# Re-staging the first projection one group further ahead in the tensor pipeline, with matching input prefetch and token-store offsets and a different PSUM bank for the routing ranks

A Trainium2 kernel in raw Bass, reviewed for correctness before it was run.

## The reference

~~~python
import numpy as np
import jax
import jax.numpy as jnp
def _softmax(x, axis=-1):
    return jax.nn.softmax(x, axis=axis)
def _gelu(x):
    return jax.nn.gelu(x, approximate=True)
def _silu(x):
    return jax.nn.silu(x)
def _sigmoid(x):
    return jax.nn.sigmoid(x)
def _layernorm(x, axis=-1, eps=1e-05):
    m = jnp.mean(x, axis=axis, keepdims=True)
    v = jnp.var(x, axis=axis, keepdims=True)
    return (x - m) / jnp.sqrt(v + eps)
def _scatter_add(tgt, idx, src, axis=0):
    return tgt.at[idx].add(src)
def _segment_sum(src, seg, n):
    return jax.ops.segment_sum(src, seg, n)
kernel_name = 'mk_audio_tower_d1_tok_audfeat512_r4_f1a555'
def setup_inputs(seed: int=0):
    np.random.seed(seed)
    _w = jnp.asarray
    def _rec_inputs():
        import jax
        import jax.numpy as jnp
        _rk = jax.random.key(seed)
        x = -0.000124254 + 0.999853 * jax.random.normal(jax.random.fold_in(_rk, 1), (64, 375, 128), jnp.float32)
        return x
    x = _rec_inputs()
    def _L0_tok_setup():
        import jax, jax.numpy as jnp
        import numpy as np
        CONTEXT_LEN = 3
        SUBSAMPLING = 3
        key = jax.random.key(seed)
        k1, k2, k3 = jax.random.split(key, 3)
        mb, T, D = (64, 250, 128)
        out_dim = 128
        inp = jax.random.normal(k1, (mb, T, D), dtype=jnp.float32)
        weight = jax.random.normal(k2, (out_dim, D * CONTEXT_LEN), dtype=jnp.float32) * 0.02
        bias = jax.random.normal(k3, (out_dim,), dtype=jnp.float32) * 0.02
        return {'input': inp, 'weight': weight, 'bias': bias}
    _L0_tok_all = _L0_tok_setup()
    _L0_tok_in = {k: v for k, v in _L0_tok_all.items() if k in ('weight', 'bias')}
    del _L0_tok_all
    def _L0_attn_setup():
        import jax, jax.numpy as jnp
        import numpy as np
        B, T, C = (4, 1024, 128)
        def _rope_tables(T, C):
            pos = jnp.arange(T - 1, -1, -1, dtype=jnp.float32)
            dim = jnp.arange(C // 2, dtype=jnp.float32)
            angle = pos[:, None] * dim[None, :]
            return (jnp.cos(angle), jnp.sin(angle))
        def _rotate(z, cos, sin):
            Bz, Tz, Cz = z.shape
            zp = z.reshape(Bz, Tz, Cz // 2, 2)
            z0, z1 = (zp[..., 0], zp[..., 1])
            r0 = cos * z0 - sin * z1
            r1 = sin * z0 + cos * z1
            return jnp.stack([r0, r1], axis=-1).reshape(Bz, Tz, Cz)
        key = jax.random.key(seed)
        ks = jax.random.split(key, 9)
        s = 0.02
        inp = {'x': jax.random.normal(ks[0], (B, T, C), dtype=jnp.float32), 'Wk': jax.random.normal(ks[1], (C, C), dtype=jnp.float32) * s, 'bk': jax.random.normal(ks[2], (C,), dtype=jnp.float32) * s, 'Wq': jax.random.normal(ks[3], (C, C), dtype=jnp.float32) * s, 'bq': jax.random.normal(ks[4], (C,), dtype=jnp.float32) * s, 'Wv': jax.random.normal(ks[5], (C, C), dtype=jnp.float32) * s, 'bv': jax.random.normal(ks[6], (C,), dtype=jnp.float32) * s, 'Wp': jax.random.normal(ks[7], (C, C), dtype=jnp.float32) * s, 'bp': jax.random.normal(ks[8], (C,), dtype=jnp.float32) * s}
        return inp
    _L0_attn_all = _L0_attn_setup()
    _L0_attn_in = {k: v for k, v in _L0_attn_all.items() if k in ('Wk', 'bk', 'Wq', 'bq', 'Wv', 'bv', 'Wp', 'bp')}
    del _L0_attn_all
    def _L0_ffn_setup():
        import jax, jax.numpy as jnp
        import numpy as np
        B, S, D, F, E, NS, K = (2, 512, 128, 512, 8, 2, 2)
        key = jax.random.key(seed)
        ks = jax.random.split(key, 6)
        scale = 0.02
        def p(k, shape):
            return jax.random.normal(k, shape, jnp.float32) * scale
        return {'x': jax.random.normal(ks[0], (B, S, D), jnp.float32), 'gate_w': p(ks[1], (E, D)), 'gate_b': jnp.zeros((E,), jnp.float32), 'sw1': p(ks[2], (NS, F, D)), 'sb1': jnp.zeros((NS, F), jnp.float32), 'sw2': p(ks[3], (NS, D, F)), 'sb2': jnp.zeros((NS, D), jnp.float32), 'rw1': p(ks[4], (E, F, D)), 'rb1': jnp.zeros((E, F), jnp.float32), 'rw2': p(ks[5], (E, D, F)), 'rb2': jnp.zeros((E, D), jnp.float32)}
    _L0_ffn_all = _L0_ffn_setup()
    _L0_ffn_in = {k: v for k, v in _L0_ffn_all.items() if k in ('gate_w', 'gate_b', 'sw1', 'sb1', 'sw2', 'sb2', 'rw1', 'rb1', 'rw2', 'rb2')}
    del _L0_ffn_all
    return {'x': x, 'L0_tok_weight': _L0_tok_in['weight'], 'L0_tok_bias': _L0_tok_in['bias'], 'L0_attn_Wk': _L0_attn_in['Wk'], 'L0_attn_bk': _L0_attn_in['bk'], 'L0_attn_Wq': _L0_attn_in['Wq'], 'L0_attn_bq': _L0_attn_in['bq'], 'L0_attn_Wv': _L0_attn_in['Wv'], 'L0_attn_bv': _L0_attn_in['bv'], 'L0_attn_Wp': _L0_attn_in['Wp'], 'L0_attn_bp': _L0_attn_in['bp'], 'L0_ffn_gate_w': _L0_ffn_in['gate_w'], 'L0_ffn_gate_b': _L0_ffn_in['gate_b'], 'L0_ffn_sw1': _L0_ffn_in['sw1'], 'L0_ffn_sb1': _L0_ffn_in['sb1'], 'L0_ffn_sw2': _L0_ffn_in['sw2'], 'L0_ffn_sb2': _L0_ffn_in['sb2'], 'L0_ffn_rw1': _L0_ffn_in['rw1'], 'L0_ffn_rb1': _L0_ffn_in['rb1'], 'L0_ffn_rw2': _L0_ffn_in['rw2'], 'L0_ffn_rb2': _L0_ffn_in['rb2']}
def reference(x, L0_tok_weight, L0_tok_bias, L0_attn_Wk, L0_attn_bk, L0_attn_Wq, L0_attn_bq, L0_attn_Wv, L0_attn_bv, L0_attn_Wp, L0_attn_bp, L0_ffn_gate_w, L0_ffn_gate_b, L0_ffn_sw1, L0_ffn_sb1, L0_ffn_sw2, L0_ffn_sb2, L0_ffn_rw1, L0_ffn_rb1, L0_ffn_rw2, L0_ffn_rb2):
    import jax
    import jax.numpy as jnp
    def _L0_tok_ref(input, weight, bias):
        import jax, jax.numpy as jnp
        import numpy as np
        CONTEXT_LEN = 3
        SUBSAMPLING = 3
        mb, T, D = input.shape
        l = CONTEXT_LEN
        N = T - l + 1
        spliced = jnp.concatenate([input[:, i:i + N, :] for i in range(l)], axis=-1)
        if SUBSAMPLING > 1:
            spliced = spliced[:, ::SUBSAMPLING, :]
        return jnp.einsum('bnk,ok->bno', spliced, weight) + bias
    def _L0_attn_ref(x, Wk, bk, Wq, bq, Wv, bv, Wp, bp):
        import jax, jax.numpy as jnp
        import numpy as np
        B, T, C = (4, 1024, 128)
        def _rope_tables(T, C):
            pos = jnp.arange(T - 1, -1, -1, dtype=jnp.float32)
            dim = jnp.arange(C // 2, dtype=jnp.float32)
            angle = pos[:, None] * dim[None, :]
            return (jnp.cos(angle), jnp.sin(angle))
        def _rotate(z, cos, sin):
            Bz, Tz, Cz = z.shape
            zp = z.reshape(Bz, Tz, Cz // 2, 2)
            z0, z1 = (zp[..., 0], zp[..., 1])
            r0 = cos * z0 - sin * z1
            r1 = sin * z0 + cos * z1
            return jnp.stack([r0, r1], axis=-1).reshape(Bz, Tz, Cz)
        Bx, Tx, Cx = x.shape
        k = x @ Wk + bk
        q = x @ Wq + bq
        v = x @ Wv + bv
        cos, sin = _rope_tables(Tx, Cx)
        k = _rotate(k, cos, sin)
        q = _rotate(q, cos, sin)
        wei = jnp.einsum('btc,bsc->bts', k, q) * Cx ** (-0.5)
        mask = jnp.tril(jnp.ones((Tx, Tx), dtype=bool))
        wei = jnp.where(mask, wei, -jnp.inf)
        wei = jax.nn.softplus(wei)
        out = wei @ v
        out = out @ Wp + bp
        return out
    def _L0_ffn_ref(x, gate_w, gate_b, sw1, sb1, sw2, sb2, rw1, rb1, rw2, rb2):
        import jax, jax.numpy as jnp
        import numpy as np
        B, S, D, F, E, NS, K = (2, 512, 128, 512, 8, 2, 2)
        b, s, d = x.shape
        t = x.reshape(-1, d)
        T = t.shape[0]
        hs = jax.nn.gelu(jnp.einsum('td,nfd->ntf', t, sw1) + sb1[:, None, :], approximate=False)
        shared = jnp.einsum('ntf,ndf->td', hs, sw2) + sb2.sum(axis=0)
        logits = t @ gate_w.T + gate_b
        probs = jax.nn.softmax(logits, axis=-1)
        top_v, top_i = jax.lax.top_k(probs, K)
        cw = jnp.zeros_like(probs).at[jnp.arange(T)[:, None], top_i].add(top_v)
        hr = jax.nn.gelu(jnp.einsum('td,efd->etf', t, rw1) + rb1[:, None, :], approximate=False)
        oe = jnp.einsum('etf,edf->etd', hr, rw2) + rb2[:, None, :]
        routed = jnp.einsum('etd,te->td', oe, cw)
        return (shared + routed).reshape(b, s, d)
    h = _L0_tok_ref(x, L0_tok_weight, L0_tok_bias)
    h = h + _L0_attn_ref(_layernorm(h, axis=-1), L0_attn_Wk, L0_attn_bk, L0_attn_Wq, L0_attn_bq, L0_attn_Wv, L0_attn_bv, L0_attn_Wp, L0_attn_bp)
    h = h + _L0_ffn_ref(_layernorm(h, axis=-1), L0_ffn_gate_w, L0_ffn_gate_b, L0_ffn_sw1, L0_ffn_sb1, L0_ffn_sw2, L0_ffn_sb2, L0_ffn_rw1, L0_ffn_rb1, L0_ffn_rw2, L0_ffn_rb2)
    return h
_drawn_inputs = setup_inputs
def setup_inputs(seed=0):
    import zlib
    import numpy as np
    out = dict(_drawn_inputs(seed))
    spreads = {'L0_ffn_gate_b': (0.0, 0.1),
     'L0_ffn_sb1': (0.0, 0.1),
     'L0_ffn_sb2': (0.0, 0.1),
     'L0_ffn_rb1': (0.0, 0.8),
     'L0_ffn_rb2': (0.0, 0.1)}
    factors = {'L0_attn_Wk': 3.109,
     'L0_attn_bk': 8.0,
     'L0_attn_Wq': 3.102,
     'L0_attn_bq': 8.0,
     'L0_ffn_rw1': 2.691}
    for name, (base, spread) in spreads.items():
        noise = np.random.default_rng([zlib.crc32(name.encode()), seed]).standard_normal(out[name].shape)
        drawn = base * np.exp(spread * noise) if base else spread * noise
        out[name] = jnp.asarray(drawn.astype(out[name].dtype))
    for name, factor in factors.items():
        out[name] = (out[name] * factor).astype(out[name].dtype)
    return out
~~~

## The kernel before

This version passed the check below.

Parts that the change does not touch are left out, as marked.

~~~python
from contextlib import ExitStack
import concourse.bass as bass
from concourse import mybir
F32 = mybir.dt.float32
F16 = mybir.dt.float16
BF16 = mybir.dt.bfloat16
I32 = mybir.dt.int32
ALU = mybir.AluOpType
ACT = mybir.ActivationFunctionType
X = mybir.AxisListType.X
ABSMAX = bass.bass_isa.ReduceOp.max
P = 128
B = 64
T = 125
CTX = 3
D = 128
E = 8
NS = 2
NE = E + NS
F = 512
FC = F // P
TOP = 2
EPS = 1e-5
GROUP = 4
NG = B // GROUP
GT = GROUP * T
TILE = 256
SUB = TILE // P
HALVES = 2
HB = B // HALVES
HG = NG // HALVES
SLOTS_USED = HB * T * TOP
HTILES = (SLOTS_USED + E * (TILE - 1)) // TILE
HTILES += HTILES % 2
NTILES = HALVES * HTILES
SLOTS = NTILES * TILE
MAXT = -(-HB * T // TILE)
SJ = B // 2
SJA = 4
WCOLS = NE * F
WSTEP = WCOLS // HG
TOPBITS = 0x7F800000
SCATTERS_PER_STEP = 1
ZROWS = 2
EXP_LN_TABLE = 6
GELU_TABLE = 10
LIFT = 2.0 ** 14
LEAST = 2.0 ** -40
def build(nc, d, out):
    x_tok = nc.dram_tensor("x_tok", [B * T, 2 * D], F16).ap()
    x_slots = nc.dram_tensor("x_slots", [SLOTS, 2 * D], F16).ap()
    y_slots = nc.dram_tensor("y_slots", [SLOTS, D], F32).ap()
    with ExitStack() as ctx:
        def sb(name, shape, dt):
            return ctx.enter_context(nc.sbuf_tensor(name, shape, dt))
        def psum(name, shape, dt):
            return ctx.enter_context(nc.psum_tensor(name, shape, dt))
        def sem(name):
            return ctx.enter_context(nc.semaphore(name))
        pre_ps = psum("pre_ps", [P, 2, 2, 512], F32)
        xp_ps = psum("xp_ps", [P, 2, 512], F32)
        y_ps = psum("y_ps", [P, 2, 512], F32)
        q_ps, qs_ps = pre_ps[:, 0, 0, :], pre_ps[:, 0, 1, :]
        k_ps, ks_ps = pre_ps[:, 1, 0, :], pre_ps[:, 1, 1, :]
        v_ps, wp_ps = q_ps, qs_ps
        s_ps, t1_ps = xp_ps[:, 0, :], xp_ps[:, 1, :]
        lg_ps = t1_ps
        t2_ps, h_ps = y_ps[:, 0, :], y_ps[:, 1, :]
        pv_ps = t2_ps
        wt = sb("wt", [P, CTX, D], F32)
        wmat = sb("wmat", [P, 6, D], F32)
        rope = sb("rope", [P, 4, T], F32)
        colb = sb("colb", [P, 4], F32)
        rowb = sb("rowb", [P, 5, D], F32)
        gateb = sb("gateb", [P, E], F32)
        ident = sb("ident", [P, P], F32)
        identh = sb("identh", [P, P], F16)
        maskl = sb("maskl", [P, 2, P], BF16)
        tri = sb("tri", [P, 2, P], BF16)
        counts_const = sb("counts_const", [P, MAXT + HTILES + E], F32)
        tile_steps = counts_const[:, 0:MAXT]
        tile_ids = counts_const[:, MAXT:MAXT + HTILES]
        prefer_low = counts_const[:, MAXT + HTILES:]
        gatew = sb("gatew", [P, E], F32)
        b1 = sb("b1", [P, NE * FC], F32)
        b2 = sb("b2", [P, E, D], F32)
        epsc = sb("epsc", [P, 2, GROUP], F32)
        ones64 = sb("ones64", [P, B], F32)
        zeros = sb("zeros", [P, ZROWS * 2 * D], F16)
        w32 = sb("w32", [P, 2, WCOLS], F32)
        whi = sb("whi", [P, 2, WCOLS], F16)
        wlo = sb("wlo", [P, 2, WCOLS], F16)
        gsplit = sb("gsplit", [P, 2, E], F16)
        mx = sb("mx", [P, 4], F32)
        mxall = sb("mxall", [P, 4], F32)
        pw = sb("pw", [P, 4], F32)
        up = sb("up", [P, 4], F32)
        down = sb("down", [P, 4], F32)
        yscale = sb("yscale", [P, 1], F32)
        flow = sb("flow", [P, 16 * 512], F32)
        taken = [0]
        def carve(n):
            taken[0] += n
            assert taken[0] <= 16 * 512
            return flow[:, taken[0] - n:taken[0]]
        x_in = carve(CTX * GT).rearrange("p (c n) -> p c n", c=CTX)
        h_all = sb("h_all", [P, B, D], F32)
        st1 = sb("st1", [P, GROUP, 6], F32)
        mv1 = sb("mv1", [P, GROUP, 2], F32)
        rs1 = sb("rs1", [P, GROUP], F32)
        ve1 = sb("ve1", [P, GROUP], F32)
        ln = carve(GROUP * D).rearrange("p (b n) -> p b n", b=GROUP)
        ln_t = carve(GT)
        rparts = carve(4 * GT).rearrange("p (a n) -> p a n", a=4)
        q_t = carve(GT)
        k_t = carve(GT)
        v_tok = carve(GROUP * D).rearrange("p (b n) -> p b n", b=GROUP)
        sp = carve(GT)
        wei = carve(GT)
# ... lines 120 to 127 left out
        logits = sb("logits", [P, B, E], F32)
        chosen = sb("chosen", [P, HB * E], BF16)
        rvec = sb("rvec", [P, 4, HB], F32)
        gatev = sb("gatev", [P, TOP, B], F32)
# ... lines 132 to 172 left out
        s_h_mm = sem("h_products")
        s_h = sem("h_stored")
        s_st1a, s_st1, s_ve1, s_rs1, s_ln = (sem(n) for n in ("ln1_stats", "ln1_moments", "ln1_var_eps", "ln1_rstd", "ln1_done"))
        s_t1, s_lnt = sem("ln1_transposed"), sem("ln1_t_stored")
# ... lines 177 to 181 left out
        s_xhi, s_xlo, s_xtok, s_hb2 = (sem(n) for n in ("x_high", "x_low", "x_tok_stored", "h2_plus_b2"))
        s_t2, s_xt, s_lg_mm, s_lg = (sem(n) for n in ("x_transposed", "x_t_stored", "gate_products", "logits_stored"))
        s_whi, s_wlo = sem("w_high"), sem("w_low")
        s_r = sem("routing_chain")
# ... lines 186 to 217 left out
        def upto(n):
            return min(n, NG) if isinstance(n, int) else n
        def pipeline(eng, stages, midway):
            stages = [(s[0], s[1], s[2] if len(s) > 2 else range(NG)) for s in stages]
            first = min(r.start - lag for _, lag, r in stages)
            last = max(r.stop - 1 - lag for _, lag, r in stages)
            lo = max(-lag for _, lag, _ in stages) + 1
            hi = min(NG - lag for _, lag, _ in stages)
            mid = HG + 1
            def step(i, where):
                for stage, lag, r in stages:
                    if where + lag in r:
                        stage(i + lag)
            for i in range(first, lo):
                step(i, i)
            with eng.Fori(lo, mid - 1) as i:
                step(i, lo)
            step(mid - 1, mid - 1)
            midway()
            with eng.Fori(mid, hi) as i:
                step(i, mid)
            for i in range(hi, last + 1):
                step(i, i)
        N_SETUP = 15
        segments = [("shared", SJA, 0), ("routed", NTILES // 2, 0), ("shared", SJ - SJA, SJA)]
        def run_units(eng, step, unroll=1):
            starts = [sum(pairs for _, pairs, _ in segments[:m]) for m in range(len(segments))]
            total = starts[-1] + segments[-1][1]
            def at(p):
                def pair(k):
# ... lines 248 to 252 left out
            def step_in_loop(kind, i, c, local):
                step(i * unroll + c, lambda k: (kind, i * unroll + (local + k)), i, c)
            p = -2
            for (kind, pairs, first), start in zip(segments, starts):
                while p < start + 2:
                    step(p, at(p), 0, p)
                    p += 1
                turns = (pairs - 4) // unroll
                if turns > 0:
                    with eng.Fori(0, turns) as i:
                        for c in range(start + 2, start + 2 + unroll):
                            step_in_loop(kind, i, c, c - start + first)
                    p += turns * unroll
            while p < total:
                step(p, at(p), 0, p)
                p += 1
        def experts_of(engine, n, lo, hi):
            _, values = nc.values_load_multi_w_load_instructions(
                tile_ex[0:1, bass.ds(n + 2, 1), lo:hi].rearrange("p n k -> p (n k)"), engines=[engine],
                min_val=0, max_val=E - 1,
                skip_runtime_bounds_check_because="a count of passed boundaries between E experts is at most E - 1")
            return values
        @block.sync
        def _(sp_eng):
            eng = sp_eng
            loads = [(wt[:], d["wt"]), (rowb[:], d["rowb"]), (ident[:], d["ident"]), (wmat[:], d["wmat"]),
                     (rope[:], d["rope"]), (colb[:], d["colb"]), (maskl[:], d["maskl"]), (identh[:], d["identh"]),
                     (gateb[:], d["gateb"]), (gatew[:], d["gatew"]), (tri[:], d["tri"]),
                     (counts_const[:], d["counts"]), (b1[:, 0:E * FC], d["rb1"]), (b1[:, E * FC:], d["sb1"]),
                     (b2[:], d["rb2"])]
            assert len(loads) == N_SETUP
            x_d = d["x"]
            def load_x(g):
                done(eng, s_h_mm, g)
                eng.dma_start(x_in, x_d[:, :, bass.ds(g * GT, GT)]).then_inc(s_x, 16)
            def store_x_tok(g):
                done_apart(eng, s_xlo, g + 1)
                eng.dma_start(x_tok[bass.ds(g * GT, GT), :].rearrange("(b t) n -> t b n", t=T),
                              xsplit[0:T].rearrange("p b h n -> p b (h n)")).then_inc(s_xtok, 16)
            for n, (dst, src) in enumerate(loads):
                eng.dma_start(dst, src).then_inc(s_setup, 16)
                if n == 1:
                    load_x(0)
            eng.dma_start(w32[:, 0, 0:E * F], d["rw1"]).then_inc(s_w32, 16)
            eng.dma_start(w32[:, 0, E * F:], d["sw1"]).then_inc(s_w32, 16)
            eng.dma_start(w32[:, 1, 0:E * F], d["rw2"]).then_inc(s_w32, 16)
            eng.dma_start(w32[:, 1, E * F:], d["sw2"]).then_inc(s_w32, 16)
            eng.wait_ge(s_const, 3)
            rows = SLOTS // P // ZROWS
            eng.dma_start(x_slots.rearrange("(p a r) n -> p a (r n)", p=P, a=rows),
                          zeros[:].rearrange("p (a n) -> p a n", a=1).to_broadcast([P, rows, ZROWS * 2 * D])
                          ).then_inc(s_zero, 16)
            for g in range(1, 3):
                load_x(g)
            with eng.Fori(3, HG + 3) as g:
                load_x(g)
                store_x_tok(g - 3)
            def load_rows(dst, h):
                eng.wait_ge(s_xtok, 16 * HG * (h + 1))
                eng.dma_start(dst[0:T], x_tok[h * HB * T:(h + 1) * HB * T, :].rearrange("(b t) n -> t b n", t=T)
                              ).then_inc(s_rows[h], 16)
            load_x(HG + 3)
            eng.wait_ge(s_wlo, HG)
            load_rows(rows_a, 0)
            store_x_tok(HG)
            with eng.Fori(HG + 4, NG) as g:
                load_x(g)
                store_x_tok(g - 3)
            for g in range(NG - 3, NG):
                store_x_tok(g)
            load_rows(rows_b, 1)
            def wait_scattered(h):
                for par in range(2):
                    eng.wait_ge(s_scat[par], 16 * TOP * HB // 2 * (h + 1))
            def load_tile(n, par):
                done_apart(eng, s_xp[par], n)
                eng.dma_start(xr_in[:, par], x_slots[bass.ds((n * 2 + par) * TILE, TILE), :]
                              .rearrange("(s p) n -> p s n", p=P)).then_inc(s_xr[par], 16)
            def store_tile(n, par):
                done_apart(eng, s_yr[par], n + 1)
                eng.dma_start(y_slots[bass.ds((n * 2 + par) * TILE, TILE), :]
                              .rearrange("(s p) n -> p s n", p=P), y_out[:, par]).then_inc(s_yst[par], 16)
            wait_scattered(0)
            for n in range(3):
                for par in range(2):
                    load_tile(n, par)
            with eng.Fori(3, HTILES // 2) as n:
                for par in range(2):
                    load_tile(n, par)
                    store_tile(n - 3, par)
            wait_scattered(1)
            with eng.Fori(HTILES // 2, NTILES // 2) as n:
                for par in range(2):
                    load_tile(n, par)
                    store_tile(n - 3, par)
            for n in range(NTILES // 2 - 3, NTILES // 2):
                for par in range(2):
                    store_tile(n, par)
            with eng.Fori(0, NG // 2) as n:
                for par in range(2):
                    g = n * 2 + par
                    done_apart(eng, s_comb[par], n + 1)
                    eng.dma_start(out[bass.ds(g * GROUP, GROUP)].rearrange("b t n -> t b n"),
                                  h_all[0:T, bass.ds(g * GROUP, GROUP), :]).then_inc(s_out, 16)
            eng.wait_ge(s_out, 16 * NG)
            eng.wait_ge(s_zero, 16)
        @block.gpsimd
        def _(pool):
            eng = pool
            nc.gpsimd.memset(epsc[:, 0], EPS)
            nc.gpsimd.memset(epsc[:, 1], -0.5)
            nc.gpsimd.memset(ones64[:], 1.0).then_inc(s_const, 1)
            nc.gpsimd.memset(zeros[:], 0.0).then_inc(s_const, 2)
            eng.wait_ge(s_const, 3)
            eng.wait_ge(s_mx, 4)
            nc.gpsimd.partition_all_reduce(mxall[:], mx[:], P, ABSMAX).then_inc(s_mxall, 1)
            def rstd1(g):
                done(eng, s_st1, g + 1)
                nc.gpsimd.tensor_tensor(ve1[0:T], mv1[0:T, :, 1], epsc[0:T, 0], ALU.add).then_inc(s_ve1, 1)
# ... lines 372 to 422 left out
            def scatter_some(i):
                for m in range(per_step):
                    scatter((i - (HG + 1)) * per_step + (1 + m))
            steps = range(HG + 1, NG + 1)
            pipeline(eng, [(rstd2, -1), (rstd1, 2), (rope_add, 1), (add_b2, -1), (add_bp, 2), (scatter_some, 0, steps)], start_scatter)
            with eng.Fori(1 + len(steps) * per_step, HB // 2) as n:
                scatter(n)
            scatter_half[0] = 1
            eng.wait_ge(s_routed, 2)
            eng.wait_ge(s_rows[1], 16)
            with eng.Fori(HB // 2, B // 2) as n:
                scatter(n)
            for par in range(2):
                eng.wait_ge(s_yst[par], 16 * NTILES // 2)
            for par in range(2):
                gather(0, par)
            with eng.Fori(1, NG // 2) as n:
                for par in range(2):
                    gather(n, par)
        @block.tensor
        def _(pe):
            eng = pe
            def h_mm(g):
                done(eng, s_h, g)
                done(eng, s_x, g + 1, 16)
                for b in range(GROUP):
                    for c in range(CTX):
                        last = nc.tensor.matmul(h_ps[0:T, b * D:(b + 1) * D], x_in[:, c, b * T:(b + 1) * T], wt[:, c, :],
                                                start=(c == 0), stop=(c == CTX - 1))
                last.then_inc(s_h_mm, 1)
            def t1(g):
                done(eng, s_lg, g - 2)
                done(eng, s_lnt, g)
                done(eng, s_ln, g + 1)
                for b in range(GROUP):
                    last = nc.tensor.transpose(t1_ps[:, b * T:(b + 1) * T], ln[0:T, b, :], ident[0:T, 0:T])
                last.then_inc(s_t1, 1)
            def qk(g):
                done(eng, s_v, g)
                done(eng, s_h2, g - 1)
                done(eng, s_rp, g)
                done(eng, s_lnt, g + 1)
                for n, dst in enumerate((q_ps, qs_ps, k_ps, ks_ps)):
                    last = nc.tensor.matmul(dst[:, 0:GT], wmat[:, n, :], ln_t, start=True, stop=True)
                last.then_inc(s_qk, 1)
            def v_mm(g):
                done(eng, s_rp, g + 1)
                for b in range(GROUP):
                    last = nc.tensor.matmul(v_ps[0:T, b * D:(b + 1) * D], ln_t[:, b * T:(b + 1) * T], wmat[:, 4, :],
                                            start=True, stop=True)
                last.then_inc(s_v_mm, 1)
            def s_mm(g):
                done(eng, s_wei, g)
                done(eng, s_rope, g + 1)
                nc.tensor.matmul(s_ps[0:T, 0:GT], maskl[0:T, 0, 0:T],
                                 maskl[0:T, 1:2, 0:T].to_broadcast([T, GROUP, T]), start=True, stop=False)
                for b in range(GROUP):
                    c = slice(b * T, (b + 1) * T)
                    last = nc.tensor.matmul(s_ps[0:T, c], q_t[:, c], k_t[:, c], start=False, stop=(b == GROUP - 1))
                last.then_inc(s_s, 1)
            def pv(g):
                done(eng, s_xt, g - 1)
                done(eng, s_v, g + 1)
                done(eng, s_wei, g + 1)
                for b in range(GROUP):
                    c = slice(b * T, (b + 1) * T)
                    last = nc.tensor.matmul(pv_ps[:, c], v_tok[0:T, b, :], wei[0:T, c], start=True, stop=True)
                last.then_inc(s_pv, 1)
            def wp(g):
                done(eng, s_rp, upto(g + 2))
                done(eng, s_att, g + 1)
                for b in range(GROUP):
                    last = nc.tensor.matmul(wp_ps[0:T, b * D:(b + 1) * D], att_t[:, b * T:(b + 1) * T], wmat[:, 5, :],
                                            start=True, stop=True)
                last.then_inc(s_wp, 1)
            t2_h = t2_ps.bitcast(F16)
            def t2(g):
                done(eng, s_att, upto(g + 2))
                done(eng, s_xlo, g + 1)
                for h in range(2):
                    for b in range(GROUP):
                        c = h * 512 + b * P
                        last = nc.tensor.transpose(t2_h[:, c:c + T], xsplit[0:T, b, h, :], identh[0:T, 0:T])
                last.then_inc(s_t2, 1)
            def lg(g):
                done(eng, s_lnt, upto(g + 3))
                done(eng, s_gs, 2)
                done(eng, s_xt, g + 1)
                for b in range(GROUP):
                    xh = xt_all[:, 0, bass.ds(g * GT + b * T, T)]
                    xl = xt_all[:, 1, bass.ds(g * GT + b * T, T)]
                    dst = lg_ps[0:T, b * E:(b + 1) * E]
                    nc.tensor.matmul(dst, xh, gsplit[:, 0], start=True, stop=False)
                    nc.tensor.matmul(dst, xh, gsplit[:, 1], start=False, stop=False)
                    last = nc.tensor.matmul(dst, xl, gsplit[:, 0], start=False, stop=True)
                last.then_inc(s_lg_mm, 1)
            def ranks(h):
                eng.wait_ge(s_chosen, h + 1)
                eng.wait_ge(s_h, (HG + 3, NG)[h])
                for n in range(2):
                    last = nc.tensor.matmul(h_ps[0:T, n * HB * E:(n + 1) * HB * E], tri[0:T, n, 0:T], chosen[0:T], start=True, stop=True)
                last.then_inc(s_rank, 1)
                eng.wait_ge(s_rank_read, h + 1)
            eng.wait_ge(s_setup, 16 * N_SETUP)
            pipeline(eng, [(s_mm, 0), (h_mm, 2), (t1, 1), (qk, 1), (pv, 0), (v_mm, 1), (wp, 0), (t2, -1), (lg, -1)], lambda: ranks(0))
            ranks(1)
            w8 = [w[:, :, :].bitcast(mybir.dt.uint8) for w in (whi, wlo)]
            def part(w, k, col, f):
                return w8[w][:, k, bass.ds(col * 2 + f * 2 * P, 2 * P)].bitcast(F16)
            def unit_up(u, par, x_hi, x_lo, n, col):
                done(eng, s_gelu, u - 1)
                for f in range(FC):
                    dst = pre_ps[:, par, f // 2, (f % 2) * TILE:(f % 2) * TILE + n]
                    hi, lo = part(0, 0, col, f), part(1, 0, col, f)
                    nc.tensor.matmul(dst, hi, x_hi, start=True, stop=False)
                    nc.tensor.matmul(dst, hi, x_lo, start=False, stop=False)
                    last = nc.tensor.matmul(dst, lo, x_hi, start=False, stop=True)
                    if f % 2:
                        last.then_inc(s_pre[f // 2], 1)
            def unit_down(u, par, m, dsts, col, first, final):
                done(eng, s_hlo, u + 1)
                for t in range(2):
                    for f in range(FC):
                        h = hhi[:, par, f, t * m:(t + 1) * m]
                        l = hlo[:, par, f, t * m:(t + 1) * m]
                        hi, lo = part(0, 1, col, f), part(1, 1, col, f)
                        nc.tensor.matmul(dsts[t], h, hi, start=first and f == 0, stop=False)
                        nc.tensor.matmul(dsts[t], h, lo, start=False, stop=False)
                        last = nc.tensor.matmul(dsts[t], l, hi, start=False, stop=final and f == FC - 1)
                last.then_inc(s_y_mm, 1)
            xp_h = [xp_ps[:, p, :].bitcast(F16) for p in range(2)]
            def transpose_tile(n, par):
                done(eng, s_xrt[par], n)
                done(eng, s_xr[par], n + 1, 16)
                for h in range(2):
                    for s in range(SUB):
                        c = h * TILE + s * P
                        last = nc.tensor.transpose(xp_h[par][:, c:c + P], xr_in[:, par, s, h * D:(h + 1) * D], identh[:])
                last.then_inc(s_xp[par], 1)
            def up_step(u, kind, n, par, expert):
                if kind == "shared":
                    cols = bass.ds(n * 2 * T, 2 * T)
                    unit_up(u, par, xt_all[:, 0, cols], xt_all[:, 1, cols], 2 * T, (E + par) * F)
                if kind == "routed":
                    done(eng, s_xrt[par], n + 1)
                    unit_up(u, par, xr_t[:, par, 0], xr_t[:, par, 1], TILE, expert * F)
            def down_step(u, kind, n, par, expert):
                if kind == "shared":
                    if par == 0:
                        done(eng, s_ysh, n)
                        if isinstance(n, int) and n == SJA:
                            for p in range(2):
                                eng.wait_ge(s_yr[p], NTILES // 2)
                    unit_down(u, par, T, [y_ps[0:T, t, 0:D] for t in range(2)], (E + par) * F, par == 0, par == 1)
                if kind == "routed":
                    if isinstance(n, int) and n == 0:
                        eng.wait_ge(s_ysh, SJA)
                    done(eng, s_yr[par], n)
                    unit_down(u, par, P, [y_ps[:, par, s * D:(s + 1) * D] for s in range(SUB)], expert * F, True, True)
            def pe_step(p, pair, i, c):
                (kind0, n0), (kind1, n1), (kind2, n2) = pair(0), pair(1), pair(2)
# ... lines 584 to 587 left out
                for par in range(2):
# ... lines 589 to 593 left out
                    else:
                        up_step(p * 2 + 4, kind2, n2, 0, experts[3])
            eng.wait_ge(s_wlo, HG)
            eng.wait_ge(s_xt, NG)
            eng.wait_ge(s_routed, 2)
            run_units(eng, pe_step)
        @block.scalar
        def _(act):
# ... lines 602 to 617 left out
            def att_out(g):
                done(eng, s_wp, g)
                done(eng, s_pv, g + 1)
                nc.scalar.activation(att_t, pv_ps[:, 0:GT], ACT.Copy).then_inc(s_att, 1)
            def x_t_out(g):
                done_apart(eng, s_t2, g + 1)
                nc.scalar.activation(
                    xt_all[:, :, bass.ds(g * GT, GT)].rearrange("p h (b t) -> p h b t", b=GROUP),
                    t2_ps.bitcast(F16).rearrange("p (h b t) -> p h b t", h=2, b=GROUP)[:, :, :, 0:T], ACT.Copy).then_inc(s_xt, 1)
            def logits_out(g):
                done_apart(eng, s_lg_mm, g + 1)
# ... lines 629 to 641 left out
            load_table(EXP_LN_TABLE)
            pipeline(eng, [(softplus_abs, 0), (ln_t_out, 1), (softplus_log, 0), (w_high, 0, range(HG)), (att_out, 0), (x_t_out, -1), (logits_out, -1)],
                     lambda: router_exp(0))
            router_exp(1)
            def gelu(u, par, n, col):
# ... lines 647 to 676 left out
        def _(dve):
# ... lines 678 to 685 left out
            for n, src in enumerate((w32[:, 0, :], b1[:], w32[:, 1, :], gatew[:])):
                nc.vector.tensor_reduce(mx[:, n:n + 1], src, X, ALU.max, apply_absolute_value=True).then_inc(s_mx, 1)
            eng.wait_ge(s_mxall, 1)
            link(nc.vector.scalar_tensor_tensor(mxall[:, 1:2], mxall[:, 0:1], float(D), mxall[:, 1:2], ALU.mult, ALU.add))
# ... lines 690 to 710 left out
            def h_out(g):
                done(eng, s_h_mm, g + 1)
                nc.vector.tensor_tensor(rows(g), h_ps[0:T, 0:GROUP * D].rearrange("p (b n) -> p b n", n=D),
                                        rowb[0:T, 0:1, :].to_broadcast([T, GROUP, D]), ALU.add).then_inc(s_h, 1)
                done_apart(eng, s_h, g + 1)
                stats(g, rows(g), st1, mv1, s_st1a, s_st1, s_ln)
            def ln_out(g):
# ... lines 718 to 750 left out
                for b in range(GROUP):
                    last = nc.vector.tensor_scalar(xn[0:T, b, :], h_all[0:T, bass.ds(g * GROUP + b, 1), :].rearrange("p b n -> p (b n)"),
                                                   mv2[0:T, b, 0:1], rs2[0:T, b:b + 1], ALU.subtract, ALU.mult)
                last.then_inc(s_xn, 1)
                done(eng, s_t2, g)
                done(eng, s_xtok, g, 16)
                done(eng, s_xn, g + 1)
                nc.vector.tensor_copy(xsplit[0:T, :, 0, :], xn[0:T]).then_inc(s_xhi, 1)
                done(eng, s_xhi, g + 1)
                nc.vector.tensor_tensor(xsplit[0:T, :, 1, :], xn[0:T], xsplit[0:T, :, 0, :], ALU.subtract).then_inc(s_xlo, 1)
            def w_low(g):
                done(eng, s_whi, g + 1)
                for n, scale in ((0, up[:, 0:1]), (1, up[:, 2:3])):
                    c = bass.ds(g * WSTEP, WSTEP)
                    last = nc.vector.scalar_tensor_tensor(wlo[:, n, c], w32[:, n, c], scale, whi[:, n, c], ALU.mult, ALU.subtract)
                last.then_inc(s_wlo, 1)
            n_r = [0]
            def link_r(ins):
                n_r[0] += 1
                ins.then_inc(s_r, 1)
                dve.wait_ge(s_r, n_r[0])
            def over_e(v):
                return v.rearrange("p (b e) -> p b e", e=1).to_broadcast([T, HB, E])
            def over_b(v):
                return v.rearrange("p (b e) -> p b e", b=1).to_broadcast([T, HB, E])
            def routing(h):
                L, A, C = logits[0:T, h * HB:(h + 1) * HB], ra[0:T], rc[0:T]
                gate_values = gatev[0:T, :, h * HB:(h + 1) * HB]
                v = [rvec[0:T, n, :] for n in range(4)]
                eng.wait_ge(s_lg, HG * (h + 1))
                eng.wait_ge(s_wlo, HG)
                link_r(nc.vector.tensor_tensor(L, L, over_b(gateb[0:T]), ALU.add))
                link_r(nc.vector.tensor_reduce(v[0], L, X, ALU.max))
                nc.vector.tensor_tensor(L, L, over_e(v[0]), ALU.subtract).then_inc(s_centred, 1)
                eng.wait_ge(s_rexp, h + 1)
                link_r(nc.vector.tensor_reduce(v[1], A, X, ALU.add))
                link_r(nc.vector.reciprocal(v[2], v[1]))
                link_r(nc.vector.tensor_tensor(A, A, over_e(v[2]), ALU.mult))
                src = A
                for k in range(TOP):
                    link_r(nc.vector.tensor_reduce(gate_values[:, k], src, X, ALU.max))
                    link_r(nc.vector.tensor_tensor(C, src, over_e(gate_values[:, k]), ALU.is_equal))
                    link_r(nc.vector.tensor_tensor(C, C, over_b(prefer_low[0:T]), ALU.mult))
                    link_r(nc.vector.tensor_reduce(v[3], C, X, ALU.max))
                    link_r(nc.vector.tensor_tensor(oh[0:T, k], over_b(prefer_low[0:T]), over_e(v[3]), ALU.is_equal))
                    if k == 0:
                        link_r(nc.vector.scalar_tensor_tensor(C, oh[0:T, 0], -2.0, A, ALU.mult, ALU.add))
                        src = C
                nc.vector.tensor_tensor(chosen[0:T].rearrange("p (b e) -> p b e", e=E), oh[0:T, 0], oh[0:T, 1], ALU.add).then_inc(s_chosen, 1)
                eng.wait_ge(s_rank, h + 1)
                rank = h_ps[0:T, 0:HB * E].rearrange("p (b e) -> p b e", e=E)
                total = h_ps[0:T, HB * E:2 * HB * E].rearrange("p (b e) -> p b e", e=E)
                for e in range(E):
                    last = nc.vector.tensor_tensor_scan(run[0:T, e, :], ones64[0:T, 0:HB], total[:, :, e], 0.0, ALU.mult, ALU.add)
                link_r(last)
                link_r(nc.vector.tensor_tensor(A, run[0:T].rearrange("p e b -> p b e"), total, ALU.subtract))
                nc.vector.tensor_tensor(A, A, rank, ALU.add).then_inc(s_rank_read, 1)
                eng.wait_ge(s_rank_read, h + 1)
                full = cmp[0:T, 0:E * MAXT].rearrange("p (e n) -> p e n", e=E)
                link_r(nc.vector.tensor_copy(te[0:T, 0], run[0:T, :, HB - 1]))
                link_r(nc.vector.tensor_tensor(full, te[0:T, 0].rearrange("p (e n) -> p e n", n=1).to_broadcast([T, E, MAXT]),
                                               tile_steps[0:T].rearrange("p (e n) -> p e n", e=1).to_broadcast([T, E, MAXT]), ALU.is_gt))
                link_r(nc.vector.tensor_reduce(te[0:T, 1], full, X, ALU.add))
                link_r(nc.vector.tensor_tensor_scan(te[0:T, 2], ones64[0:T, 0:E], te[0:T, 1], 0.0, ALU.mult, ALU.add))
                link_r(nc.vector.tensor_tensor(te[0:T, 3], te[0:T, 2], te[0:T, 1], ALU.subtract))
                link_r(nc.vector.tensor_scalar(te[0:T, 3], te[0:T, 3], float(TILE), float(h * HTILES * TILE), ALU.mult, ALU.add))
                passed = cmp[0:1, 0:HTILES * (E - 1)].rearrange("p (n e) -> p n e", e=E - 1)
                link_r(nc.vector.tensor_tensor(passed, tile_ids[0:1].rearrange("p (n e) -> p n e", e=1).to_broadcast([1, HTILES, E - 1]),
                                               te[0:1, 2, 0:E - 1].rearrange("p (n e) -> p n e", n=1).to_broadcast([1, HTILES, E - 1]), ALU.is_ge))
                link_r(nc.vector.tensor_reduce(tile_exf[:], passed, X, ALU.add))
                by_pair = tile_exf[:].rearrange("p (n k) -> p n k", k=2)
                for lo, hi, row, k in ((0, 2, 2, 0), (2, 3, 1, 1), (3, 4, 0, 0)):
                    row += h * HTILES // 2
                    link_r(nc.vector.tensor_copy(tile_ex[:, row:row + HTILES // 2, lo:hi], by_pair[:, :, k:k + hi - lo]))
                link_r(nc.vector.tensor_tensor(A, A, over_b(te[0:T, 3]), ALU.add))
                for k in range(TOP):
                    link_r(nc.vector.tensor_tensor(C, oh[0:T, k], A, ALU.mult))
                    link_r(nc.vector.tensor_reduce(posf[0:T, :, k], C, X, ALU.add))
                nc.vector.tensor_copy(pos[0:T, h * HB:(h + 1) * HB], posf[0:T]).then_inc(s_routed, 1)
                eng.wait_ge(s_routed, h + 1)
            link_r(nc.vector.memset(tile_ex[:], 0))
            pipeline(eng, [(h2_out, -1), (h_out, 2), (weights, 0), (rope_parts, 1), (x_out, -1), (v_out, 1), (ln_out, 2),
                           (w_low, 0, range(HG))], lambda: routing(0))
            routing(1)
            def split(u, par, n):
                g = gel[:, par].rearrange("p (f n) -> p f n", f=FC)[:, :, 0:n]
                done(eng, s_y_mm, u - 1)
                done(eng, s_gelu, u + 1)
                nc.vector.tensor_scalar(hhi[:, par, :, 0:n], g, up[:, 1:2], None, ALU.mult).then_inc(s_hhi, 1)
                done(eng, s_hhi, u + 1)
                nc.vector.scalar_tensor_tensor(hlo[:, par, :, 0:n], g, up[:, 1:2], hhi[:, par, :, 0:n], ALU.mult, ALU.subtract).then_inc(s_hlo, 1)
            def add_shared(u, j):
                done(eng, s_y_mm, u + 1)
                hj = h_all[0:T, bass.ds(j * 2, 2), :]
                nc.vector.scalar_tensor_tensor(hj, y_ps[0:T, :, 0:D], yscale[0:T], hj, ALU.mult, ALU.add).then_inc(s_ysh, 1)
            def tile_output(u, n, par, e):
                done(eng, s_yst[par], n, 16)
                done(eng, s_y_mm, u + 1)
                nc.vector.scalar_tensor_tensor(
                    y_out[:, par], y_ps[:, par, 0:SUB * D].rearrange("p (s n) -> p s n", n=D), yscale[:],
                    b2[:, bass.ds(e, 1), :].to_broadcast([P, SUB, D]), ALU.mult, ALU.add).then_inc(s_yr[par], 1)
            def combine(n, par):
# ... lines 853 to 882 left out
            run_units(eng, dve_step, unroll=4)
            for g in range((SJ - SJA) // 2 + 1, NG):
                combine(g // 2, g % 2)
def kernel(**inputs):
    import numpy as np
    import concourse.bacc as bacc
    from concourse.bass_utils import run_bass_kernel_spmd
    import ml_dtypes
# ... lines 891 to 900 left out
    sin = np.repeat(np.sin(angle), 2, axis=0) * np.tile([-1.0, 1.0], D // 2)[:, None]
# ... lines 902 to 908 left out
    arrays = {
# ... lines 910 to 927 left out
        "maskl": np.stack([eye, masked], axis=1).astype(ml_dtypes.bfloat16),
        "tri": np.stack([earlier, np.ones((P, P), np.float32)], axis=1).astype(ml_dtypes.bfloat16),
        "counts": on_all(counts),
    }
    arrays = {k: np.ascontiguousarray(v) for k, v in arrays.items()}
    nc = bacc.Bacc("TRN2", target_bir_lowering=False, num_devices=1)
    d = {k: nc.dram_tensor(f"in_{k}", v.shape, mybir.dt.from_np(v.dtype), kind="ExternalInput").ap() for k, v in arrays.items()}
    out = nc.dram_tensor("out", [B, T, D], F32, kind="ExternalOutput").ap()
# ... lines 936 to 939 left out
~~~

## The change

The projection `h_mm` now runs three groups ahead of the attention step and sits after `t2` in the tensor engine's step, so the layernorm chain of a coming group finds its product ready when the vector engine reaches `h_out`. The sync queue follows: it loads one more `x` group up front and stores `x_tok` four groups behind the load. Because `h_ps` now holds a pending product at the half-way point, the routing rank products move to the bank shared by `pv_ps` and `t2_ps`, and `ranks` waits for that bank's last reader.

~~~diff
--- before.py
+++ after.py
@@ -65,9 +65,9 @@
         v_ps, wp_ps = q_ps, qs_ps
         s_ps, t1_ps = xp_ps[:, 0, :], xp_ps[:, 1, :]
         lg_ps = t1_ps
         t2_ps, h_ps = y_ps[:, 0, :], y_ps[:, 1, :]
-        pv_ps = t2_ps
+        pv_ps = rank_ps = t2_ps
         wt = sb("wt", [P, CTX, D], F32)
         wmat = sb("wmat", [P, 6, D], F32)
         rope = sb("rope", [P, 4, T], F32)
         colb = sb("colb", [P, 4], F32)
@@ -301,25 +301,25 @@
             rows = SLOTS // P // ZROWS
             eng.dma_start(x_slots.rearrange("(p a r) n -> p a (r n)", p=P, a=rows),
                           zeros[:].rearrange("p (a n) -> p a n", a=1).to_broadcast([P, rows, ZROWS * 2 * D])
                           ).then_inc(s_zero, 16)
-            for g in range(1, 3):
+            for g in range(1, 4):
                 load_x(g)
-            with eng.Fori(3, HG + 3) as g:
+            with eng.Fori(4, HG + 4) as g:
                 load_x(g)
-                store_x_tok(g - 3)
+                store_x_tok(g - 4)
             def load_rows(dst, h):
                 eng.wait_ge(s_xtok, 16 * HG * (h + 1))
                 eng.dma_start(dst[0:T], x_tok[h * HB * T:(h + 1) * HB * T, :].rearrange("(b t) n -> t b n", t=T)
                               ).then_inc(s_rows[h], 16)
-            load_x(HG + 3)
+            load_x(HG + 4)
             eng.wait_ge(s_wlo, HG)
             load_rows(rows_a, 0)
             store_x_tok(HG)
-            with eng.Fori(HG + 4, NG) as g:
+            with eng.Fori(HG + 5, NG) as g:
                 load_x(g)
-                store_x_tok(g - 3)
-            for g in range(NG - 3, NG):
+                store_x_tok(g - 4)
+            for g in range(NG - 4, NG):
                 store_x_tok(g)
             load_rows(rows_b, 1)
             def wait_scattered(h):
                 for par in range(2):
@@ -517,15 +517,15 @@
                     last = nc.tensor.matmul(dst, xl, gsplit[:, 0], start=False, stop=True)
                 last.then_inc(s_lg_mm, 1)
             def ranks(h):
                 eng.wait_ge(s_chosen, h + 1)
-                eng.wait_ge(s_h, (HG + 3, NG)[h])
+                eng.wait_ge(s_xt, HG * (h + 1))
                 for n in range(2):
-                    last = nc.tensor.matmul(h_ps[0:T, n * HB * E:(n + 1) * HB * E], tri[0:T, n, 0:T], chosen[0:T], start=True, stop=True)
+                    last = nc.tensor.matmul(rank_ps[0:T, n * HB * E:(n + 1) * HB * E], tri[0:T, n, 0:T], chosen[0:T], start=True, stop=True)
                 last.then_inc(s_rank, 1)
                 eng.wait_ge(s_rank_read, h + 1)
             eng.wait_ge(s_setup, 16 * N_SETUP)
-            pipeline(eng, [(s_mm, 0), (h_mm, 2), (t1, 1), (qk, 1), (pv, 0), (v_mm, 1), (wp, 0), (t2, -1), (lg, -1)], lambda: ranks(0))
+            pipeline(eng, [(s_mm, 0), (t1, 1), (qk, 1), (pv, 0), (v_mm, 1), (wp, 0), (t2, -1), (h_mm, 3), (lg, -1)], lambda: ranks(0))
             ranks(1)
             w8 = [w[:, :, :].bitcast(mybir.dt.uint8) for w in (whi, wlo)]
             def part(w, k, col, f):
                 return w8[w][:, k, bass.ds(col * 2 + f * 2 * P, 2 * P)].bitcast(F16)
@@ -797,10 +797,10 @@
                         link_r(nc.vector.scalar_tensor_tensor(C, oh[0:T, 0], -2.0, A, ALU.mult, ALU.add))
                         src = C
                 nc.vector.tensor_tensor(chosen[0:T].rearrange("p (b e) -> p b e", e=E), oh[0:T, 0], oh[0:T, 1], ALU.add).then_inc(s_chosen, 1)
                 eng.wait_ge(s_rank, h + 1)
-                rank = h_ps[0:T, 0:HB * E].rearrange("p (b e) -> p b e", e=E)
-                total = h_ps[0:T, HB * E:2 * HB * E].rearrange("p (b e) -> p b e", e=E)
+                rank = rank_ps[0:T, 0:HB * E].rearrange("p (b e) -> p b e", e=E)
+                total = rank_ps[0:T, HB * E:2 * HB * E].rearrange("p (b e) -> p b e", e=E)
                 for e in range(E):
                     last = nc.vector.tensor_tensor_scan(run[0:T, e, :], ones64[0:T, 0:HB], total[:, :, e], 0.0, ALU.mult, ALU.add)
                 link_r(last)
                 link_r(nc.vector.tensor_tensor(A, run[0:T].rearrange("p e b -> p b e"), total, ALU.subtract))
~~~

## The check

The check is the build for the chip, then a run in the instruction-level simulator with its race detector on. The run must end, and the outputs must be finite and agree with the reference within bounds. The ways it can end:

A. it passes
B. a data race: two accesses to the same memory (SBUF, PSUM or DRAM) that nothing orders, a PSUM bank conflict among them
C. a semaphore race: a wait that different increments can meet, or an increment or clear that is not ordered with a wait and can change what the wait sees
D. deadlock or hang: instructions wait on each other for ever, whether the build finds the cycle, the simulator stops, or the run times out
E. NaN or inf turns up in an output or on the way
F. wrong values: finite, but they differ from the reference by more than the check allows
G. a read of memory that was never written or still holds another tile's data, or an access out of bounds
H. the build refuses the kernel: no space, an operand or instruction that the hardware rules do not allow, or a check of the builder such as low-precision accumulation
I. the chip stops the program with an error

## The review, before the run

Constants: NG = 16, HG = 8, GT = 500, HB·E = 256.

**Pipeline bounds on the tensor engine.** With lags 3, 1, 0 and -1, `first` is -3, `lo` 2, `mid` 9, `hi` 13 and `last` 16. `h_mm` gets 0..4 in steps -3..1, 5..10 in the first loop, 11 in step 8 and 12..15 in the second loop. Each group runs once, and step 13 drops it. The other stages keep their groups; `upto` still clamps the peeled tail.

**Sync queue counts.** Loads are 0, 1..3, 4..11, 12, 13..15: sixteen. Stores are 0..7, 8, 9..11, 12..15: sixteen, in order. `load_rows(rows_a, 0)` needs `16 * HG` on `s_xtok`, and stores 0..7 precede it. The smallest dynamic store index is 4 - 4 = 0.

**x_in, one buffer.** `load_x(g)` waits `done(eng, s_h_mm, g)`, so `h_mm(g-1)` has finished reading. `h_mm(g)` waits for 16(g+1) on `s_x`, and only one load is in flight, so that semaphore is unambiguous.

**h_ps.** `h_mm(g)` waits `done(eng, s_h, g)`, so `h_out(g-1)` has read the bank. `h_out(g)` waits on `s_h_mm`. Only these two stages use the bank now until the experts.

**Deadlock, steady state.** `h_mm(g)` is in PE step g-3 after `t2(g-4)`. It needs `h_out(g-1)`, in DVE step g-3 and fed by `h_mm(g-1)` from PE step g-4. It also needs `load_x(g)`, queued behind `store_x_tok(g-5)`, which needs `x_out(g-5)` from DVE step g-4. `t2(g-4)` needs `x_out(g-4)` in DVE step g-3; what it and the DVE stages ahead of it need from PE comes from PE step g-4 or from earlier in PE step g-3. No edge points forward. Keeping the old store offset of three would have made `load_x(g)` wait for `store_x_tok(g-4)`, which is tighter; the offset was moved.

**Deadlock, half-way.** `routing(0)` needs `lg(7)`, which follows `h_mm(11)` in PE step 8. That needs `h_out(10)` (DVE step 8, before routing) and `load_x(11)`, behind `store_x_tok(6)`. `load_x(12)` needs only `h_mm(11)`. Then `rows_a` loads, with stores 0..7 available by DVE step 8. `store_x_tok(8)` waits past routing, but PE step 9 already has its `load_x(12)`. `load_x(13)` is wanted only in step 10.

**Rank bank, the place deserving least trust.** `rank_ps` is `y_ps[:, 0, :]`; two products of 256 fp32 fill its 512 columns exactly. At `ranks(0)` the last users are `pv(8)`, read by `att_out(8)`, and `t2(7)`, read by `x_t_out(7)`. `t2(7)` waits `done(eng, s_att, upto(g + 2))` = 9. `eng.wait_ge(s_xt, HG * (h + 1))` = 8 covers the transpose read. The next writer is `pv(9)`, after `eng.wait_ge(s_rank_read, h + 1)`, and the last DVE read increments that semaphore. ScalarE cannot touch the bank meanwhile, because `att_out(9)` needs `pv(9)`. For h = 1 the waits are 16 on `s_xt` and 2 on `s_rank_read`.

`h_mm(11)`'s pending product in bank 1 survives the rank products. Clearing written-bits is per bank, as the Trainium skill's PSUM page says, and both rank products are complete single matmuls with `start=True`.

**Lost wait on s_h = NG.** It used to protect bank 1 before the expert `y_ps` writes. `t1(15)` waits `s_ln` = 16, and `ln_out(15)` follows `h_out(15)` on DVE. `s_rank_read` = 2 also follows it. Ordering remains.

**Numerics and shapes.** The same operands produce the same products. No dtype changed, and both rank readers were renamed with the writer.

The remaining doubt is in omitted code: aliases of `flow`, and any other use of `h_ps`.

A 91%, B 3%, C 1%, D 3%, E 0.3%, F 1%, G 0.4%, H 0.2%, I 0.1%.

Forecast: A

## The result

The version passed the check.

## Which parts matter

Each of these was run through the same check:

- the change without its part at lines 305 to 309 (from `for g in range(1, 3):`) of the kernel before: deadlocked ("DeadlockException: Deadlock detected! / simulate(): machine quiescent with 42 timeline(s) still parked — deadlock: /   core 0 I-105: parked on SemWait { wait: SyncWait { sync_type: semaphore, id: 109, ant_name: Some("h_products"), wait_mode: sem_ge_imm, wait_value: Some(12), wait_reg: None }, receive_overhead_ns: 0 }")
- the change without its part at lines 521 to 523 (from `eng.wait_ge(s_h, (HG + 3, NG)[h])`) of the kernel before: read memory that it had not written, or went out of bounds ("RuntimeError: Attempt to read data for psum tensor y_ps (id: 3) accessed memory that's partially uninitialized")

## Why

Three things moved together: the load and store order on sync, the place of `h_mm`, and the bank of the rank products. Here NG = 16, HG = 8, GT = 500. The body of `done` is left out; its calls read as "wait until n stages are done".

**Every group is loaded once, in order.** The new code loads 0, then 1..3, then 4..11 in the loop, then 12 by `load_x(HG + 4)`, then 13..15. Stores are 0..7, 8, 9..11, 12..15.

The first run decides this. With lines 305 to 309 left as before, the loop covers 3..10 and the next load is still `load_x(HG + 4)`, so group 11 is never loaded. On PE, `h_mm(11)` in the peeled step 8 waits for 12 · 16 = 192 on `s_x`, and eleven loads give 176. The waiter is sync's next load, `load_x(12)`, which waits in `done(eng, s_h_mm, g)` for twelve products.

That fits the tool's `h_products` and `wait_value: Some(12)`. The twelfth load cannot issue until `h_mm(11)` has run, and `h_mm(11)` wants a twelfth load. The message names no engine. `h_out(11)` has the same threshold, but it comes after `routing(0)` on DVE, and that waits for `lg(7)`, which follows `h_mm(11)` on PE.

**The rank bank is free and is filled.** At the half-way point `h_mm(11)` has been issued and its product waits in `h_ps`, because `h_out(11)` belongs to DVE step 9, after `routing(0)`. The old bank then has no good wait value. With 11 on `s_h`, the ranks overwrite the product. With 12, `ranks(0)` waits for `h_out(11)`, which comes after `routing(0)`, which waits for `s_rank`. Neither form was run alone.

In the new bank the last users are `pv(8)` and `t2(7)`. `t2(7)` waits for nine on `s_att`, so `att_out(8)` has read. `eng.wait_ge(s_xt, HG * (h + 1))` covers the read by `x_t_out(7)`. `lg(7)`, earlier on PE, already waits `done(eng, s_xt, g + 1)`, the same eight, so the new line restates an order PE already has. The next writer, `pv(9)`, comes after `eng.wait_ge(s_rank_read, h + 1)`.

The second run restores both the old wait and the old target `h_ps`, while DVE reads `rank_ps`. The ranks land in one bank and the reads go to the other. `pv` writes columns 0..499 of that bank, and `t2` ends at half-word 1020, so column 511 was never written. `total` reaches it, since it reads 256..511. This agrees with "accessed memory that's partially uninitialized" on `y_ps`. The mismatch, not the missing `s_xt` wait, explains that failure.

**The h_ps handoff.** `h_mm(g)` waits `done(eng, s_h, g)`, and `h_out(g)` waits for `s_h_mm`. The rank products use `start=True` in another bank; the Trainium skill's PSUM page limits the clearing of written-bits to one bank, so the pending product is untouched.

**The dropped wait for sixteen on s_h.** `t1(15)` still waits for `s_ln` = 16, and `ln_out(15)` needs `h_out(15)`. The expert writes to `y_ps` stay behind that read.

**Not settled.** A full return to the old sync order, `h_mm` left second in the step, and removal of the `s_xt` wait alone were not run. No time was shown, so the gain is open.

## On a chip

The pass does not show whether running the projection earlier saves time on a chip; nothing shown measures that. The Trainium skill's PSUM page says that two engines in one bank and quadrant at once raise an error there, so a clean chip run rests on the semaphore order read from the code.

## The review in hindsight

The forecast was right. The runs bear on two of its steps and agree with both. The first was the count of loads, "0, 1..3, 4..11, 12, 13..15: sixteen"; the run with the old first loop lacks exactly group 11 and deadlocks. The second was the check that "both rank readers were renamed with the writer"; the run with the old wait and the old writer in `ranks` reads unwritten PSUM.

The review also saw that `h_mm(11)`'s product is pending at the half-way point and that the lost wait on `s_h` is replaced through `t1(15)`.

One refinement: it credits `eng.wait_ge(s_xt, HG * (h + 1))` with covering the transpose read, but `lg(7)` on PE already waits for the same eight. That does not change the verdict.

## What to carry to other kernels

When a producer is moved one group further ahead, list every index that the prefetch side issues across its prologue, loops and peeled steps; one skipped load can deadlock a producer that counts loads. Check what is pending in each bank at any break in the pipeline, since a bank that used to be empty there may now hold a product. When scratch results move to another bank, move the writer and all readers together, and check the waits against the last readers and the next writer of the new bank.
